# Two layers of masked multi-head cross-attention with residual and layer norm

A Trainium2 kernel in raw Bass, and a series of changes to it. Each change is traced through the code, then its result is given.

The kernel runs 32 units, two layers of 16 batches, through a software pipeline in which phase `t` works on several units at once: scores for `t`, transposed scores for `t - 2`, the output of `t - 3`, and normalisation of `t - 4` and `t - 5`. Queries and keys are split into three bf16 parts, written to DRAM scratch by the Sync queue and read back into `q_stack` and `k_stack`, so that one matmul over 72 rows sums all part products; three further rows subtract the row maximum. The Tensor engine fills eight PSUM banks; the Scalar engine takes exponentials and copies banks out, the Vector engine does maxima, values and normalisation, and Pool does most of the splits, the output bias and the affine steps. Each engine has its own instruction stream with a fixed order of slots, and counted semaphores order everything that crosses engines. `K_PLAN` and `V_PLAN` place the key and value projections of batches 2 to 15 in phases and slots; batches 0 and 1 are projected in the head.

## The inputs

The reference program's inputs, by name, type and shape:

~~~text
x: float32 [16, 128, 256]
ctx_2048: float32 [16, 128, 256]
mask_Bx1xSxS2_ff0: float32 [16, 1, 128, 128]
L0_xattn_Wq: float32 [256, 256]
L0_xattn_bq: float32 [256]
L0_xattn_Wk: float32 [256, 64]
L0_xattn_bk: float32 [64]
L0_xattn_Wv: float32 [256, 64]
L0_xattn_bv: float32 [64]
L0_xattn_Wo: float32 [256, 256]
L0_xattn_bo: float32 [256]
L0_xattn_gamma: float32 [256]
L0_xattn_beta: float32 [256]
L1_xattn_Wq: float32 [256, 256]
L1_xattn_bq: float32 [256]
L1_xattn_Wk: float32 [256, 64]
L1_xattn_bk: float32 [64]
L1_xattn_Wv: float32 [256, 64]
L1_xattn_bv: float32 [64]
L1_xattn_Wo: float32 [256, 256]
L1_xattn_bo: float32 [256]
L1_xattn_gamma: float32 [256]
L1_xattn_beta: float32 [256]
~~~

## The kernel

This version passes the check below.

~~~python
from contextlib import ExitStack
import concourse.bass as bass
import numpy as np
from concourse import mybir
F32 = mybir.dt.float32
BF16 = mybir.dt.bfloat16
I32 = mybir.dt.int32
ALU = mybir.AluOpType
ACT = mybir.ActivationFunctionType
AX = mybir.AxisListType
P = 128
LAYERS, BATCH, L, S, D = 2, 16, 128, 128, 256
HEADS, KV, HD = 32, 8, 8
GROUP = HEADS // KV
KT = D // P
UNITS = LAYERS * BATCH
PARTS = 3
TERM_ROWS = PARTS * HD * PARTS
MAX_ROW = TERM_ROWS
STACK_ROWS = MAX_ROW + PARTS
RING, KEY_RING, PARTS_RING = 4, 3, 8
STORES = 4
STRIPS, PAIR = 4, 2
STRIP = 32
V_COLS = PAIR * (STRIPS * STRIP + HD)
KVD = KV * HD
SCALE = float(HD) ** -0.5
EPS = 1e-6
TWO_ONES = float(np.array([0x3F803F80], np.uint32).view(np.float32)[0])
CONTEXT_LOADS = (((0, 1), None), ((1, 2), None), ((2, 4), None), ((4, 6), 0), ((6, 8), 1), ((8, 12), 2), ((12, 16), 5))
X_T_LOADS = (((0, 1), None), ((1, 2), None), ((2, 4), None), ((4, 8), 1), ((8, 12), 4), ((12, 16), 7))
X_LOADS = (((0, 2), 1), ((2, 5), 2), ((5, 8), 4), ((8, 12), 6), ((12, 16), 9))
ROWS_PHASE, W_O_PHASE, LATER_W_PHASE = 0, 2, 10
K_SLOT, V_SLOT = 5, 3
KV_PLAN = {t: ((2 * t + 2, 2, 2), (2 * t + 3, 5, 5)) for t in range(3)}
K_PLAN = {(t, slot): b for t, plan in KV_PLAN.items() for b, slot, _ in plan}
V_PLAN = {(t, slot): b for t, plan in KV_PLAN.items() for b, _, slot in plan}
for n, late in enumerate(range(8, BATCH)):
    K_PLAN[3 + 3 * (n // 2) + n % 2, K_SLOT] = late
    V_PLAN[4 + 3 * (n // 2) + n % 2, V_SLOT] = late
O_BANK_PHASES = 2
CLEARED = (0, 8, 12, 16)
CLEAR_STEPS = 1 + LAYERS * PAIR
LAST_PHASE = UNITS + 4
def live(u):
    return 0 <= u < UNITS
def first_layer(u):
    return 0 <= u < BATCH
def need(engine, sem, count):
    if count > 0:
        engine.wait_ge(sem, count)
def group_of(loads, b):
    return next(n for n, ((low, high), _) in enumerate(loads) if low <= b < high)
def q_reads(u):
    return max(4 * u - 2, 0)
def keys_of(t):
    return [K_PLAN[t, slot] for slot in range(KV) if (t, slot) in K_PLAN]
def projected(plan, t, slot):
    return 2 + sum((at, s) < (t, slot) for at, s in plan)
def cross_attention(nc, x, x_t, c_t, mask, w_q, w_kv, w_o, b_q, b_k, b_v, rows, out):
    with ExitStack() as ctx:
        def sb(name, shape, dt):
            return ctx.enter_context(nc.sbuf_tensor(name, shape, dt))
        def sem(name):
            return ctx.enter_context(nc.semaphore(name))
        q_scratch = nc.dram_tensor("q_scratch", (UNITS, PARTS, P, KT * L), BF16).ap()
        k_scratch = nc.dram_tensor("k_scratch", (BATCH, PARTS, LAYERS, HD, KV * S), BF16).ap()
        x_sb = sb("x_sb", [P, BATCH, D], F32)
        xT_sb = sb("xT_sb", [P, BATCH, KT, L], F32)
        cT_sb = sb("cT_sb", [P, BATCH, KT, S], F32)
        mask_sb = sb("mask_sb", [P, BATCH, S], F32)
        wq_sb = sb("wq_sb", [P, LAYERS, KT, D], F32)
        wkv_sb = sb("wkv_sb", [P, KT, 2, LAYERS * KVD], F32)
        wo_sb = sb("wo_sb", [P, LAYERS, KT, D], F32)
        bq_sb = sb("bq_sb", [P, LAYERS, KT], F32)
        bq_scaled = sb("bq_scaled", [P, LAYERS, KT], F32)
        bk_sb = sb("bk_sb", [LAYERS * KVD, 1], F32)
        bv_sb = sb("bv_sb", [P, LAYERS, KVD], F32)
        rows_sb = sb("rows_sb", [P, LAYERS, 3, D], F32)
        identf = sb("identf", [P, P], F32)
        qT = sb("qT", [P, 2, KT * L], F32)
        kT = sb("kT", [P, KEY_RING, S], F32)
        q_rest = sb("q_rest", [P, KT * L], F32)
        k_rest = sb("k_rest", [P, S], F32)
        head_q_rest = sb("head_q_rest", [P, L], F32)
        head_k_rest = sb("head_k_rest", [P, S], F32)
        q_parts = sb("q_parts", [P, 2, PARTS, KT * L], BF16)
        k_parts = sb("k_parts", [P, PARTS_RING, PARTS, S], BF16)
        q_stack = sb("q_stack", [P, RING, HEADS, L], BF16)
        k_stack = sb("k_stack", [P, RING, KV, S], BF16)
        row_max = sb("row_max", [P, 2, HEADS], F32)
        max_neg = sb("max_neg", [PARTS * HEADS, L], F32)
        max_rest = sb("max_rest", [HEADS, L], F32)
        max_parts = sb("max_parts", [PARTS * HEADS, 2, L], BF16)
        v_ones = sb("v_ones", [P, LAYERS, BATCH, V_COLS], F32)
        probs = sb("probs", [P, 2, KV, GROUP * L], F32)
        oT_sb = sb("oT_sb", [P, GROUP * L], F32)
        recip = sb("recip", [P, 16, PAIR], F32)
        attn = sb("attn", [P, D], F32)
        attnT = sb("attnT", [P, KT, L], F32)
        x_bo = sb("x_bo", [P, 2, D], F32)
        z = sb("z", [P, D], F32)
        stats = sb("stats", [P, 6], F32)
        mean_var = sb("mean_var", [P, 2], F32)
        var_eps = sb("var_eps", [P, 1], F32)
        minus_half = sb("minus_half", [P, 1], F32)
        rstd = sb("rstd", [P, 1], F32)
        normed = sb("normed", [P, D], F32)
        scaled = sb("scaled", [P, D], F32)
        mask_top = sb("mask_top", [P, 2], F32)
        mask_any = sb("mask_any", [P, 2], F32)
        mask_most = sb("mask_most", [P, 1], F32)
        no_mask_flag = sb("no_mask_flag", [P, 1], I32)
        def bank(name):
            return ctx.enter_context(nc.psum_tensor(name, [P, 512], F32))
        s_bank = [bank("s_bank0"), bank("s_bank1")]
        t_bank = [bank("t_bank0"), bank("t_bank1")]
        oT_bank = bank("oT_bank")
        o_bank = bank("o_bank")
        qk_bank = bank("qk_bank")
        misc_bank = bank("misc_bank")
        weights_loaded = sem("weights_loaded")
        kv_weights_loaded = sem("kv_weights_loaded")
        biases_loaded = sem("biases_loaded")
        bv_loaded = sem("bv_loaded")
        rows_loaded = sem("rows_loaded")
        wo_loaded = sem("wo_loaded")
        later_weights_loaded = sem("later_weights_loaded")
        context_loaded = [sem(f"context_loaded{n}") for n in range(len(CONTEXT_LOADS))]
        x_t_loaded = [sem(f"x_t_loaded{n}") for n in range(len(X_T_LOADS))]
        x_loaded = [sem(f"x_loaded{n}") for n in range(len(X_LOADS))]
        mask_loaded = [sem("mask_loaded0"), sem("mask_loaded1")]
        ident_step = sem("ident_step")
        k_padded = sem("k_padded")
        v_padded = sem("v_padded")
        v_padded_later = sem("v_padded_later")
        bias_scaled = sem("bias_scaled")
        mask_step = sem("mask_step")
        mask_reduced = sem("mask_reduced")
        flag_ready = sem("flag_ready")
        q_projected = sem("q_projected")
        k_projected = sem("k_projected")
        v_projected = sem("v_projected")
        q_read = sem("q_read")
        k_read = sem("k_read")
        v_ready = sem("v_ready")
        head_q_split = sem("head_q_split")
        head_k_split = sem("head_k_split")
        q_split = sem("q_split")
        k_split = sem("k_split")
        q_stored = [sem("q_stored0"), sem("q_stored1")]
        k_stored = [sem(f"k_stored{n}") for n in range(STORES)]
        q_loaded = sem("q_loaded")
        k_loaded = sem("k_loaded")
        scores_ready = sem("scores_ready")
        max_done = sem("max_done")
        maxT_ready = sem("maxT_ready")
        max_negated = sem("max_negated")
        max_split = sem("max_split")
        max_loaded = sem("max_loaded")
        scoresT_ready = sem("scoresT_ready")
        exp_done = sem("exp_done")
        oT_ready = sem("oT_ready")
        oT_copied = sem("oT_copied")
        o_ready = sem("o_ready")
        recip_done = sem("recip_done")
        o_normed = sem("o_normed")
        attnT_ready = sem("attnT_ready")
        attnT_copied = sem("attnT_copied")
        proj_ready = sem("proj_ready")
        x_bo_ready = sem("x_bo_ready")
        norm_step = sem("norm_step")
        rstd_step = sem("rstd_step")
        affine_step = sem("affine_step")
        yT_ready = sem("yT_ready")
        yT_copied = sem("yT_copied")
        y_left = sem("y_left")
        NORM_STEPS = 4
        SPLIT_STEPS = 3
        MAX_STEPS = 4
        def wait_k_split(engine, b):
            if b == 0:
                engine.wait_ge(head_k_split, SPLIT_STEPS)
            else:
                engine.wait_ge(k_split, SPLIT_STEPS * b)
        block = ctx.enter_context(nc.Block())
        @block.sync
        def _(sp):
            def load_context(n):
                (low, high), _ = CONTEXT_LOADS[n]
                sp.dma_start(cT_sb[:, low:high], c_t.rearrange("p (b k) l -> p b k l", b=BATCH)[:, low:high]
                             ).then_inc(context_loaded[n], 16)
            def load_x_t(n):
                (low, high), _ = X_T_LOADS[n]
                sp.dma_start(xT_sb[:, low:high], x_t.rearrange("p (b k) l -> p b k l", b=BATCH)[:, low:high]
                             ).then_inc(x_t_loaded[n], 16)
            def load_x(n):
                (low, high), _ = X_LOADS[n]
                sp.dma_start(x_sb[:, low:high], x[low:high].rearrange("b l d -> l b d")).then_inc(x_loaded[n], 16)
            def store_q(u):
                if u == 0:
                    sp.wait_ge(head_q_split, 2 + SPLIT_STEPS)
                sp.wait_ge(q_split, SPLIT_STEPS * (u + 1))
                sp.dma_start(q_scratch[u].rearrange("a p n -> p a n"), q_parts[:, u % 2]).then_inc(q_stored[u % 2], 16)
            def store_k(b):
                wait_k_split(sp, b)
                need(sp, k_stored[b % STORES], 16 * (b // STORES))
                sp.dma_start(k_scratch[b].rearrange("c a d (h s) -> (a d h) c s", h=KV), k_parts[:, b % PARTS_RING]
                             ).then_inc(k_stored[b % STORES], 16)
            def load_q(u):
                need(sp, scoresT_ready, KV * (u - RING + 1))
                sp.wait_ge(q_stored[u % 2], 16 * (u // 2 + 1))
                need(sp, q_loaded, 16 * u)
                sp.dma_start(q_stack[0:TERM_ROWS, u % RING].rearrange("p h l -> p (h l)"),
                             q_scratch[u].rearrange("a (d h) n -> (a d) (h n)", d=HD).unsqueeze(1)
                             .broadcast_to([PARTS * HD, PARTS, HEADS * L])).then_inc(q_loaded, 16)
            def load_k(u):
                b, layer = u % BATCH, u // BATCH
                if layer == 0:
                    sp.wait_ge(k_stored[b % STORES], 16 * (b // STORES + 1))
                if u == 0:
                    sp.wait_ge(k_padded, 1)
                need(sp, k_loaded, 16 * PARTS * u)
                for part in range(PARTS):
                    sp.dma_start(k_stack[part * HD * PARTS:(part + 1) * HD * PARTS, u % RING].rearrange("p h s -> p (h s)"),
                                 k_scratch[b, :, layer].rearrange("c d n -> d c n")).then_inc(k_loaded, 16)
            def load_max(u):
                sp.wait_ge(max_split, MAX_STEPS * (u + 1))
                need(sp, max_loaded, 16 * u)
                sp.dma_start(q_stack[MAX_ROW:STACK_ROWS, u % RING],
                             max_parts[:, u % 2].rearrange("p (o l) -> p o l", o=1)).then_inc(max_loaded, 16)
            def head():
                sp.dma_start(wq_sb[:, 0], w_q[0].rearrange("(k p) n -> p k n", p=P)).then_inc(weights_loaded, 16)
                load_x_t(0)
                sp.dma_start(wkv_sb[:].rearrange("p k a n -> p k (a n)"),
                             w_kv.rearrange("(k p) n -> p k n", p=P)).then_inc(kv_weights_loaded, 16)
                load_context(0)
                load_x_t(1)
                load_context(1)
                sp.dma_start(bv_sb[:].rearrange("p a n -> p (a n)"), b_v.partition_broadcast(P)).then_inc(bv_loaded, 16)
                store_q(0)
                store_k(0)
                load_q(0)
                load_k(0)
                load_context(2)
                load_x_t(2)
                store_q(1)
                store_k(1)
            def phase(t):
                if live(t + 1):
                    load_q(t + 1)
                    load_k(t + 1)
                for b in keys_of(t - 1):
                    if b != t + 1:
                        store_k(b)
                for n, (_, at) in enumerate(CONTEXT_LOADS):
                    if at == t:
                        load_context(n)
                u = t - 5
                if live(u) and not first_layer(u):
                    sp.wait_ge(affine_step, 2 * (u + 1))
                    sp.dma_start(out[u - BATCH], x_sb[:, u - BATCH]).then_inc(y_left, 16)
                if live(t - 1):
                    load_max(t - 1)
                for n, (_, at) in enumerate(X_T_LOADS):
                    if at == t:
                        load_x_t(n)
                if t == ROWS_PHASE:
                    sp.dma_start(rows_sb[:].rearrange("p a r n -> p (a r n)"),
                                 rows.partition_broadcast(P)).then_inc(rows_loaded, 16)
                for n, (_, at) in enumerate(X_LOADS):
                    if at == t:
                        load_x(n)
                if t == W_O_PHASE:
                    sp.dma_start(wo_sb[:, 0], w_o[0].rearrange("(k p) n -> p k n", p=P)).then_inc(wo_loaded, 16)
                if t == LATER_W_PHASE:
                    sp.dma_start(wq_sb[:, 1], w_q[1].rearrange("(k p) n -> p k n", p=P)).then_inc(later_weights_loaded, 16)
                    sp.dma_start(wo_sb[:, 1], w_o[1].rearrange("(k p) n -> p k n", p=P)).then_inc(later_weights_loaded, 16)
                if live(t + 2):
                    store_q(t + 2)
                for b in keys_of(t):
                    if b == t + 2:
                        store_k(b)
            head()
            for t in range(LAST_PHASE + 1):
                phase(t)
            sp.wait_ge(y_left, 16 * BATCH)
            for n in range(STORES):
                sp.wait_ge(k_stored[n], 16 * BATCH // STORES)
            for n in range(2):
                sp.wait_ge(q_stored[n], 16 * UNITS // 2)
        @block.gpsimd
        def _(pool):
            def split(f, rest, parts, step, done):
                need(pool, step, done)
                nc.gpsimd.tensor_tensor(rest, f, parts[0], ALU.subtract).then_inc(step, 1)
                nc.gpsimd.tensor_tensor(parts[1], f, parts[0], ALU.subtract).then_inc(step, 1)
                pool.wait_ge(step, done + 2)
                nc.gpsimd.tensor_tensor(parts[2], rest, parts[1], ALU.subtract).then_inc(step, 1)
            def split_q(u):
                pool.wait_ge(q_read, q_reads(u + 1))
                n = L if u == 0 else KT * L
                split(qT[:, u % 2, 0:n], q_rest[:, 0:n], [q_parts[:, u % 2, a, 0:n] for a in range(PARTS)],
                      q_split, SPLIT_STEPS * u)
            def split_k(b):
                pool.wait_ge(k_read, 2 * (b + 1))
                split(kT[:, b % KEY_RING], k_rest[:], [k_parts[:, b % PARTS_RING, a] for a in range(PARTS)],
                      k_split, SPLIT_STEPS * (b - 1))
            def split_max(u):
                parts, done = max_parts[:, u % 2], MAX_STEPS * u
                pool.wait_ge(max_negated, u + 1)
                need(pool, max_loaded, 16 * (u - 1))
                nc.gpsimd.tensor_copy(parts, max_neg[:]).then_inc(max_split, 1)
                pool.wait_ge(max_split, done + 1)
                nc.gpsimd.tensor_tensor(max_rest[:], max_neg[0:HEADS], parts[0:HEADS], ALU.subtract).then_inc(max_split, 1)
                pool.wait_ge(max_split, done + 2)
                nc.gpsimd.tensor_tensor(parts[0:2 * HEADS], max_neg[0:2 * HEADS], parts[0:2 * HEADS], ALU.subtract
                                        ).then_inc(max_split, 1)
                pool.wait_ge(max_split, done + 3)
                nc.gpsimd.tensor_tensor(parts[0:HEADS], max_rest[:], parts[0:HEADS], ALU.subtract).then_inc(max_split, 1)
            def add_bias(u):
                layer, b = u // BATCH, u % BATCH
                if u == 0:
                    pool.wait_ge(rows_loaded, 16)
                if layer == 0:
                    pool.wait_ge(x_loaded[group_of(X_LOADS, b)], 16)
                else:
                    pool.wait_ge(affine_step, 2 * (b + 1))
                need(pool, norm_step, NORM_STEPS * (u - 2) + 1)
                nc.gpsimd.tensor_tensor(x_bo[:, u % 2], x_sb[:, b], rows_sb[:, layer, 0], ALU.add).then_inc(x_bo_ready, 1)
            def inverse_deviation(u):
                pool.wait_ge(norm_step, NORM_STEPS * u + 3)
                nc.gpsimd.tensor_scalar(var_eps[:], mean_var[:, 1:2], EPS, None, ALU.add).then_inc(rstd_step, 1)
                pool.wait_ge(rstd_step, 2 * u + 1)
                nc.gpsimd.tensor_tensor(rstd[:], var_eps[:], minus_half[:], ALU.pow).then_inc(rstd_step, 1)
            def affine(u):
                layer, b = u // BATCH, u % BATCH
                pool.wait_ge(norm_step, NORM_STEPS * (u + 1))
                nc.gpsimd.tensor_tensor(scaled[:], normed[:], rows_sb[:, layer, 1], ALU.mult).then_inc(affine_step, 1)
                pool.wait_ge(affine_step, 2 * u + 1)
                pool.wait_ge(x_bo_ready, u + 1)
                nc.gpsimd.tensor_tensor(x_sb[:, b], scaled[:], rows_sb[:, layer, 2], ALU.add).then_inc(affine_step, 1)
            def clear_values(n):
                low, high = CLEARED[n + 1:n + 3]
                nc.gpsimd.memset(v_ones[:, :, low:high], 0.0).then_inc(v_padded_later, 1)
                pool.wait_ge(v_padded_later, n * CLEAR_STEPS + 1)
                for layer in range(LAYERS):
                    for a in range(PAIR):
                        first = a * STRIPS * STRIP + PAIR * HD + a
                        nc.gpsimd.memset(v_ones[:, layer, low:high, first:first + 3 * STRIP + 1:STRIP], 1.0
                                         ).then_inc(v_padded_later, 1)
            def head():
                nc.gpsimd.memset(identf[:], 0.0).then_inc(ident_step, 1)
                nc.gpsimd.memset(minus_half[:], -0.5)
                pool.wait_ge(ident_step, 1)
                nc.gpsimd.affine_select(out=identf[:], in_=identf[:], compare_op=ALU.not_equal, fill=1.0, base=0,
                                        pattern=[[-1, P]], channel_multiplier=1).then_inc(ident_step, 1)
                clear_values(0)
                clear_values(1)
                split_q(0)
                pool.wait_ge(mask_step, 2)
                nc.gpsimd.partition_all_reduce(mask_any[:], mask_top[:], P, bass.bass_isa.ReduceOp.max
                                               ).then_inc(mask_reduced, 1)
                split_q(1)
                split_k(1)
            def phase(t):
                if live(t - 5):
                    affine(t - 5)
                if live(t - 1):
                    split_max(t - 1)
                if live(t - 4):
                    inverse_deviation(t - 4)
                if live(t - 3):
                    add_bias(t - 3)
                if live(t + 2):
                    split_q(t + 2)
                for slot in range(KV):
                    if (t, slot) in K_PLAN:
                        split_k(K_PLAN[t, slot])
            head()
            for t in range(LAST_PHASE + 1):
                phase(t)
        @block.scalar
        def _(act):
            def exp(u, kv):
                act.wait_ge(scoresT_ready, KV * u + kv + 1)
                if kv == 0:
                    need(act, oT_ready, u - 1)
                nc.scalar.activation(probs[:, u % 2, kv], t_bank[kv % 2][:], ACT.Exp).then_inc(exp_done, 1)
            def read_q(u, k, bank):
                layer = u // BATCH
                act.wait_ge(q_projected, 1 if u == 0 else 2 * (u + 1))
                if k == 0 and u >= 2:
                    act.wait_ge(q_split, SPLIT_STEPS * (u - 1))
                    act.wait_ge(q_stored[u % 2], 16 * (u // 2))
                    if u == 2:
                        act.wait_ge(head_q_split, 2 + SPLIT_STEPS)
                for q in (qT[:, u % 2, k * L:(k + 1) * L], q_parts[:, u % 2, 0, k * L:(k + 1) * L]):
                    nc.scalar.activation(q, bank[:, k * L:(k + 1) * L], ACT.Identity,
                                         bias=bq_scaled[:, layer, k:k + 1], scale=SCALE).then_inc(q_read, 1)
            def read_k(b, source):
                act.wait_ge(k_projected, b + 1)
                if b >= KEY_RING:
                    wait_k_split(act, b - KEY_RING)
                if b >= PARTS_RING:
                    act.wait_ge(k_stored[b % STORES], 16 * ((b - PARTS_RING) // STORES + 1))
                for k in (kT[:, b % KEY_RING], k_parts[:, b % PARTS_RING, 0]):
                    nc.scalar.activation(k, source[:, 0:S], ACT.Identity, bias=bk_sb[:, 0:1]).then_inc(k_read, 1)
            def copy_oT(u):
                act.wait_ge(oT_ready, u + 1)
                need(act, o_ready, u)
                nc.scalar.activation(oT_sb[:], oT_bank[:], ACT.Copy).then_inc(oT_copied, 1)
            def copy_attnT(u):
                act.wait_ge(attnT_ready, u + 1)
                need(act, proj_ready, u)
                nc.scalar.activation(attnT[:], o_bank[:, 0:D].rearrange("p (k l) -> p k l", k=KT),
                                     ACT.Copy).then_inc(attnT_copied, 1)
            def copy_yT(u):
                act.wait_ge(yT_ready, u + 1)
                nc.scalar.activation(xT_sb[:, u], qk_bank[:, 0:D].rearrange("p (k l) -> p k l", k=KT),
                                     ACT.Copy).then_inc(yT_copied, 1)
            def head():
                act.dma_start(bq_sb[:], b_q).then_inc(biases_loaded, 16)
                act.dma_start(bk_sb[:], b_k).then_inc(biases_loaded, 16)
                act.wait_ge(biases_loaded, 32)
                nc.scalar.activation(bq_scaled[:], bq_sb[:], ACT.Copy, scale=SCALE).then_inc(bias_scaled, 1)
                for n in range(2):
                    low, high = n * BATCH // 2, (n + 1) * BATCH // 2
                    act.dma_start(mask_sb[:, low:high], mask[low:high].rearrange("b o l s -> l (b o) s")
                                  ).then_inc(mask_loaded[n], 16)
                act.wait_ge(bias_scaled, 1)
                read_q(0, 0, t_bank[0])
                read_k(0, qk_bank)
                read_q(1, 0, o_bank)
                read_q(1, 1, o_bank)
                read_k(1, oT_bank)
            def phase(t):
                def slot(kv):
                    if live(t - 2):
                        exp(t - 2, kv)
                    if kv == 1 and first_layer(t - 6):
                        copy_yT(t - 6)
                    if kv == 2 and live(t - 3):
                        copy_oT(t - 3)
                    if kv in (4, 5) and live(t + 2):
                        read_q(t + 2, kv - 4, qk_bank)
                    if kv == 6 and live(t - 3):
                        copy_attnT(t - 3)
                    if t <= O_BANK_PHASES:
                        if (t, kv) in K_PLAN:
                            read_k(K_PLAN[t, kv], o_bank)
                    elif kv == KV - 1 and (t, K_SLOT) in K_PLAN:
                        read_k(K_PLAN[t, K_SLOT], misc_bank)
                for kv in range(KV):
                    slot(kv)
            head()
            for t in range(LAST_PHASE + 1):
                phase(t)
        @block.vector
        def _(dve):
            def maximum(u, kv):
                dve.wait_ge(scores_ready, KV * u + kv + 1)
                if kv == 0:
                    need(dve, maxT_ready, u - 1)
                nc.vector.tensor_reduce(row_max[:, u % 2, GROUP * kv:GROUP * (kv + 1)],
                                        s_bank[kv % 2][:].rearrange("p (g s) -> p g s", g=GROUP),
                                        AX.X, ALU.max).then_inc(max_done, 1)
            def negate_max(u):
                dve.wait_ge(maxT_ready, u + 1)
                need(dve, max_split, MAX_STEPS * u)
                nc.vector.tensor_scalar(max_neg[:], misc_bank[0:PARTS * HEADS, 0:L], -1.0, None,
                                        ALU.mult).then_inc(max_negated, 1)
            def normalise(u):
                o = o_bank[:].rearrange("p (n c) -> p n c", c=STRIP)
                dve.wait_ge(o_ready, u + 1)
                nc.vector.reciprocal(recip[:], o[:, :, PAIR * HD:PAIR * (HD + 1)]).then_inc(recip_done, 1)
                dve.wait_ge(recip_done, u + 1)
                need(dve, attnT_ready, u)
                nc.vector.tensor_tensor(attn[:].rearrange("p (n a d) -> p n a d", a=PAIR, d=HD),
                                        o[:, :, 0:PAIR * HD].rearrange("p n (a d) -> p n a d", a=PAIR),
                                        recip[:].unsqueeze(3).broadcast_to([P, 16, PAIR, HD]),
                                        ALU.mult).then_inc(o_normed, 1)
            def add_input(u):
                dve.wait_ge(proj_ready, u + 1)
                dve.wait_ge(x_bo_ready, u + 1)
                need(dve, norm_step, NORM_STEPS * u)
                nc.vector.tensor_tensor(z[:], o_bank[:, 0:D], x_bo[:, u % 2], ALU.add).then_inc(norm_step, 1)
            def moments(u):
                done = NORM_STEPS * u
                dve.wait_ge(norm_step, done + 1)
                nc.vector.bn_stats(stats[:], z[:]).then_inc(norm_step, 1)
                dve.wait_ge(norm_step, done + 2)
                nc.vector.bn_aggr(mean_var[:], stats[:]).then_inc(norm_step, 1)
            def standardise(u):
                dve.wait_ge(rstd_step, 2 * (u + 1))
                need(dve, affine_step, 2 * u - 1)
                nc.vector.tensor_scalar(normed[:], z[:], mean_var[:, 0:1], rstd[:, 0:1],
                                        ALU.subtract, ALU.mult).then_inc(norm_step, 1)
            def values(b, source):
                dve.wait_ge(v_projected, b + 1)
                for n in range(2):
                    if b == CLEARED[n + 1]:
                        dve.wait_ge(v_padded_later, (n + 1) * CLEAR_STEPS)
                for layer in range(LAYERS):
                    to = v_ones[:, layer, b].rearrange("p (a x) -> p a x", a=PAIR)[:, :, 0:STRIPS * STRIP]
                    nc.vector.tensor_tensor(
                        to.rearrange("p a (j c) -> p a j c", c=STRIP)[:, :, :, 0:HD],
                        source[:, layer * KVD:(layer + 1) * KVD].rearrange("p (a j d) -> p a j d", a=PAIR, d=HD),
                        bv_sb[:, layer].rearrange("p (a j d) -> p a j d", a=PAIR, d=HD),
                        ALU.add).then_inc(v_ready, 1)
            def clear_values():
                nc.vector.memset(v_ones[:, :, CLEARED[0]:CLEARED[1]], 0.0).then_inc(v_padded, 1)
                dve.wait_ge(v_padded, 1)
                for layer in range(LAYERS):
                    for a in range(PAIR):
                        first = a * STRIPS * STRIP + PAIR * HD + a
                        nc.vector.memset(v_ones[:, layer, CLEARED[0]:CLEARED[1], first:first + 3 * STRIP + 1:STRIP], 1.0
                                         ).then_inc(v_padded, 1)
            def head_query():
                q = qT[:, 0, L:2 * L]
                parts = [q_parts[:, 0, a, L:2 * L] for a in range(PARTS)]
                dve.wait_ge(bias_scaled, 1)
                dve.wait_ge(q_projected, 2)
                nc.vector.tensor_scalar(q, t_bank[1][:, L:2 * L], SCALE, bq_scaled[:, 0, 1:2],
                                        ALU.mult, ALU.add).then_inc(head_q_split, 1)
                dve.wait_ge(head_q_split, 1)
                nc.vector.tensor_copy(parts[0], q).then_inc(head_q_split, 1)
                dve.wait_ge(head_q_split, 2)
                nc.vector.tensor_tensor(head_q_rest[:], q, parts[0], ALU.subtract).then_inc(head_q_split, 1)
                nc.vector.tensor_tensor(parts[1], q, parts[0], ALU.subtract).then_inc(head_q_split, 1)
                dve.wait_ge(head_q_split, 4)
                nc.vector.tensor_tensor(parts[2], head_q_rest[:], parts[1], ALU.subtract).then_inc(head_q_split, 1)
            def head_key():
                parts = [k_parts[:, 0, a] for a in range(PARTS)]
                dve.wait_ge(k_read, 2)
                nc.vector.tensor_tensor(head_k_rest[:], kT[:, 0], parts[0], ALU.subtract).then_inc(head_k_split, 1)
                nc.vector.tensor_tensor(parts[1], kT[:, 0], parts[0], ALU.subtract).then_inc(head_k_split, 1)
                dve.wait_ge(head_k_split, 2)
                nc.vector.tensor_tensor(parts[2], head_k_rest[:], parts[1], ALU.subtract).then_inc(head_k_split, 1)
            def head():
                clear_values()
                head_query()
                head_key()
                nc.vector.memset(k_stack[64:96].rearrange("p r h l -> p (r h l)").bitcast(F32), TWO_ONES
                                 ).then_inc(k_padded, 1)
                dve.wait_ge(bv_loaded, 16)
                dve.wait_ge(v_padded, CLEAR_STEPS)
                values(0, misc_bank)
                for n in range(2):
                    dve.wait_ge(mask_loaded[n], 16)
                    nc.vector.tensor_reduce(mask_top[:, n:n + 1], mask_sb[:, n * BATCH // 2:(n + 1) * BATCH // 2],
                                            AX.XY, ALU.max, apply_absolute_value=True).then_inc(mask_step, 1)
                values(1, s_bank[1])
                dve.wait_ge(mask_reduced, 1)
                nc.vector.tensor_tensor(mask_most[:], mask_any[:, 0:1], mask_any[:, 1:2], ALU.max).then_inc(mask_step, 1)
                dve.wait_ge(mask_step, 3)
                nc.vector.tensor_scalar(no_mask_flag[:], mask_most[:], 0.0, None, ALU.is_equal).then_inc(flag_ready, 1)
            def phase(t):
                def slot(kv):
                    if kv == 5 and live(t - 3):
                        normalise(t - 3)
                    if live(t):
                        maximum(t, kv)
                    if kv == 1 and live(t - 1):
                        negate_max(t - 1)
                    if kv == 1 and live(t - 4):
                        add_input(t - 4)
                    if kv == 2 and live(t - 4):
                        moments(t - 4)
                    if kv == 6 and live(t - 4):
                        standardise(t - 4)
                    if (t, kv - 1) in V_PLAN:
                        values(V_PLAN[t, kv - 1], misc_bank)
                for kv in range(KV):
                    slot(kv)
            head()
            for t in range(LAST_PHASE + 1):
                phase(t)
        @block.tensor
        def _(pe):
            def scores(u, kv, masked):
                n, r = KV * u + kv, u % RING
                if kv == 0:
                    pe.wait_ge(q_loaded, 16 * (u + 1))
                    pe.wait_ge(k_loaded, 16 * PARTS * (u + 1))
                if n == 1:
                    pe.wait_ge(v_ready, 2 * LAYERS)
                need(pe, max_done, n - 1)
                for g in range(GROUP):
                    mm = nc.tensor.matmul(s_bank[kv % 2][:, g * S:(g + 1) * S],
                                          q_stack[0:TERM_ROWS, r, GROUP * kv + g], k_stack[0:TERM_ROWS, r, kv],
                                          start=(g == 0), stop=(g == GROUP - 1 and not masked), skip_group_check=True)
                if masked:
                    mm = nc.tensor.matmul(s_bank[kv % 2][:].rearrange("p (g s) -> p g s", g=GROUP), identf[:],
                                          mask_sb[:, u % BATCH].unsqueeze(1).broadcast_to([P, GROUP, S]),
                                          start=False, stop=True, skip_group_check=True)
                mm.then_inc(scores_ready, 1)
            def scoresT(u, kv, masked):
                n, r = KV * u + kv, u % RING
                if kv == 0:
                    pe.wait_ge(max_loaded, 16 * (u + 1))
                need(pe, exp_done, n - 1)
                mm = nc.tensor.matmul(t_bank[kv % 2][:], k_stack[0:STACK_ROWS, r, kv],
                                      q_stack[0:STACK_ROWS, r, GROUP * kv:GROUP * (kv + 1)],
                                      start=True, stop=not masked)
                if masked:
                    mm = nc.tensor.matmul(t_bank[kv % 2][:].rearrange("p (g l) -> p g l", g=GROUP),
                                          mask_sb[:, u % BATCH], identf[:].unsqueeze(1).broadcast_to([P, GROUP, L]),
                                          start=False, stop=True)
                mm.then_inc(scoresT_ready, 1)
            def query(u, n, bank, first):
                layer, b = u // BATCH, u % BATCH
                for k in range(KT):
                    mm = nc.tensor.matmul(bank[:, n * L:(n + 1) * L], wq_sb[:, layer, k, n * P:(n + 1) * P],
                                          xT_sb[:, b, k], start=(first and k == 0), stop=(k == KT - 1),
                                          skip_group_check=True)
                mm.then_inc(q_projected, 1)
            def key(b, bank):
                for k in range(KT):
                    mm = nc.tensor.matmul(bank[:, 0:S], wkv_sb[:, k, 0], cT_sb[:, b, k],
                                          start=(k == 0), stop=(k == KT - 1))
                mm.then_inc(k_projected, 1)
            def value(b, bank):
                for k in range(KT):
                    mm = nc.tensor.matmul(bank[:, 0:LAYERS * KVD], cT_sb[:, b, k], wkv_sb[:, k, 1],
                                          start=(k == 0), stop=(k == KT - 1))
                mm.then_inc(v_projected, 1)
            def project_q(u, n):
                layer, b = u // BATCH, u % BATCH
                if n == 0:
                    if u > 2:
                        pe.wait_ge(q_read, q_reads(u))
                    need(pe, yT_copied, min(u - 7, BATCH))
                    if u == BATCH:
                        pe.wait_ge(later_weights_loaded, 32)
                    if layer == 0:
                        pe.wait_ge(x_t_loaded[group_of(X_T_LOADS, b)], 16)
                    else:
                        pe.wait_ge(yT_copied, b + 1)
                    if u == 2:
                        pe.wait_ge(k_read, 2)
                query(u, n, qk_bank, n == 0)
            def project_k(b, t):
                pe.wait_ge(context_loaded[group_of(CONTEXT_LOADS, b)], 16)
                pe.wait_ge(k_read, 2 * b)
                if t <= O_BANK_PHASES:
                    pe.wait_ge(q_read, q_reads(2))
                    key(b, o_bank)
                else:
                    pe.wait_ge(max_negated, t)
                    pe.wait_ge(v_ready, LAYERS * projected(V_PLAN, t, K_SLOT))
                    key(b, misc_bank)
            def project_v(b, t, slot):
                need(pe, max_negated, t)
                if t > O_BANK_PHASES:
                    pe.wait_ge(k_read, 2 * projected(K_PLAN, t, slot))
                pe.wait_ge(v_ready, LAYERS * b)
                value(b, misc_bank)
            def transpose_max(u):
                pe.wait_ge(max_done, KV * (u + 1))
                need(pe, max_negated, u)
                pe.wait_ge(k_read, 2 * projected(K_PLAN, u + 1, 0))
                pe.wait_ge(v_ready, LAYERS * projected(V_PLAN, u + 1, 0))
                for a in range(PARTS):
                    mm = nc.tensor.matmul(misc_bank[a * HEADS:(a + 1) * HEADS, 0:L], row_max[:, u % 2], identf[:],
                                          start=True, stop=True)
                mm.then_inc(maxT_ready, 1)
            def probs_v(u, a):
                pe.wait_ge(exp_done, KV * u + STRIPS * (a + 1))
                if a == 0:
                    need(pe, oT_copied, u)
                    if u == 0:
                        pe.wait_ge(k_read, 4)
                    if first_layer(u):
                        pe.wait_ge(v_ready, LAYERS * (u + 1))
                for j in range(STRIPS):
                    kv = a * STRIPS + j
                    mm = nc.tensor.matmul(oT_bank[STRIP * j:STRIP * (j + 1)],
                                          v_ones[:, u // BATCH, u % BATCH, kv * STRIP:(kv + 1) * STRIP],
                                          probs[:, u % 2, kv], start=(a == 0), stop=(a == PAIR - 1))
                if a == PAIR - 1:
                    mm.then_inc(oT_ready, 1)
            def transpose_o(u):
                pe.wait_ge(oT_copied, u + 1)
                need(pe, norm_step, NORM_STEPS * (u - 1) + 1)
                pe.wait_ge(k_read, 2 * projected(K_PLAN, O_BANK_PHASES + 1, 0))
                for g in range(GROUP):
                    mm = nc.tensor.transpose(o_bank[:, g * P:(g + 1) * P], oT_sb[:, g * L:(g + 1) * L], identf[:])
                mm.then_inc(o_ready, 1)
            def transpose_attn(u):
                pe.wait_ge(o_normed, u + 1)
                for k in range(KT):
                    mm = nc.tensor.transpose(o_bank[:, k * L:(k + 1) * L], attn[:, k * P:(k + 1) * P], identf[:])
                mm.then_inc(attnT_ready, 1)
            def project_out(u):
                pe.wait_ge(attnT_copied, u + 1)
                if u == 0:
                    pe.wait_ge(wo_loaded, 16)
                for k in range(KT):
                    mm = nc.tensor.matmul(o_bank[:, 0:D], attnT[:, k], wo_sb[:, u // BATCH, k],
                                          start=(k == 0), stop=(k == KT - 1))
                mm.then_inc(proj_ready, 1)
            def transpose_y(u):
                pe.wait_ge(affine_step, 2 * (u + 1))
                pe.wait_ge(q_read, q_reads(u + 8))
                for k in range(KT):
                    mm = nc.tensor.transpose(qk_bank[:, k * L:(k + 1) * L], x_sb[:, u, k * P:(k + 1) * P], identf[:])
                mm.then_inc(yT_ready, 1)
            def head():
                pe.wait_ge(weights_loaded, 16)
                pe.wait_ge(x_t_loaded[0], 16)
                for n in range(KT):
                    query(0, n, t_bank[n], True)
                pe.wait_ge(kv_weights_loaded, 16)
                pe.wait_ge(context_loaded[0], 16)
                key(0, qk_bank)
                value(0, misc_bank)
                pe.wait_ge(x_t_loaded[1], 16)
                for n in range(KT):
                    query(1, n, o_bank, n == 0)
                pe.wait_ge(context_loaded[1], 16)
                key(1, oT_bank)
                value(1, s_bank[1])
            def phase(t, masked):
                def slot(kv):
                    if live(t):
                        scores(t, kv, masked)
                    if live(t - 2):
                        scoresT(t - 2, kv, masked)
                    if (t, kv) in K_PLAN:
                        project_k(K_PLAN[t, kv], t)
                    if (t, kv) in V_PLAN:
                        project_v(V_PLAN[t, kv], t, kv)
                slot(0)
                if first_layer(t - 6):
                    transpose_y(t - 6)
                if live(t - 4):
                    project_out(t - 4)
                slot(1)
                if live(t - 1):
                    transpose_max(t - 1)
                if live(t - 3):
                    probs_v(t - 3, 1)
                slot(2)
                if live(t + 2):
                    project_q(t + 2, 0)
                slot(3)
                if live(t + 2):
                    project_q(t + 2, 1)
                slot(4)
                if live(t - 3):
                    transpose_o(t - 3)
                slot(5)
                slot(6)
                if live(t - 2):
                    probs_v(t - 2, 0)
                if live(t - 3):
                    transpose_attn(t - 3)
                slot(7)
            head()
            pe.wait_ge(ident_step, 2)
            pe.wait_ge(flag_ready, 1)
            no_mask = pe.value_load(no_mask_flag[0:1, 0:1])
            with pe.If(no_mask):
                for t in range(LAST_PHASE + 1):
                    phase(t, False)
            with pe.Else():
                for t in range(LAST_PHASE + 1):
                    phase(t, True)
def kernel(**inputs):
    import concourse.bacc as bacc
    from concourse.bass_utils import run_bass_kernel_spmd
    def both(name):
        return [np.asarray(inputs[f"L{n}_xattn_{name}"]) for n in range(LAYERS)]
    q_order = np.arange(D).reshape(HEADS // 2, 2, HD).transpose(1, 2, 0).reshape(-1)
    k_order = np.arange(KVD).reshape(KV, HD).T.reshape(-1)
    o_order = np.arange(D).reshape(PAIR, STRIPS, GROUP, HD).transpose(2, 1, 0, 3).reshape(-1)
    x, context = np.asarray(inputs["x"]), np.asarray(inputs["ctx_2048"])
    def features_first(a):
        return a.reshape(BATCH, L, KT, P).transpose(3, 0, 2, 1).reshape(P, BATCH * KT, L)
    arrays = {
        "x": x,
        "x_t": features_first(x),
        "c_t": features_first(context),
        "mask": np.asarray(inputs["mask_Bx1xSxS2_ff0"]),
        "w_q": np.stack([w[:, q_order] for w in both("Wq")]),
        "w_kv": np.concatenate([w[:, k_order] for w in both("Wk")] + both("Wv"), axis=1),
        "w_o": np.stack([w[o_order] for w in both("Wo")]),
        "b_q": np.stack([b[q_order].reshape(KT, P) for b in both("bq")]).transpose(2, 0, 1),
        "b_k": np.concatenate([b[k_order] for b in both("bk")])[:, None],
        "b_v": np.concatenate(both("bv")),
        "rows": np.stack([np.concatenate(r) for r in zip(both("bo"), both("gamma"), both("beta"))]).reshape(-1),
    }
    nc = bacc.Bacc("TRN2", target_bir_lowering=False, num_devices=1)
    arrays = {name: np.ascontiguousarray(a) for name, a in arrays.items()}
    args = [nc.dram_tensor(name, a.shape, mybir.dt.from_np(a.dtype), kind="ExternalInput").ap()
            for name, a in arrays.items()]
    result = nc.dram_tensor("result", (BATCH, L, D), F32, kind="ExternalOutput").ap()
    cross_attention(nc, *args, result)
    done = run_bass_kernel_spmd(nc, [arrays], core_ids=[0])
    return done.results[0]["result"]
~~~

## The check

Each version is built for the chip and then run in the instruction-level simulator with its race detector on. The run must end, and the outputs must be finite and agree with the reference within bounds. A version can fail by a data race (a PSUM bank conflict among them), a semaphore race, a deadlock, NaN or inf, wrong values, a read of memory that it has not written, or a refusal by the build. The simulator fills memory that was never written with NaN and refuses most reads of bytes that still belong to an earlier tile.

## Change 1, to the kernel above

~~~diff
--- before.py
+++ after.py
@@ -27,19 +27,20 @@
 SCALE = float(HD) ** -0.5
 EPS = 1e-6
 TWO_ONES = float(np.array([0x3F803F80], np.uint32).view(np.float32)[0])
-CONTEXT_LOADS = (((0, 1), None), ((1, 2), None), ((2, 4), None), ((4, 6), 0), ((6, 8), 1), ((8, 12), 2), ((12, 16), 5))
+CONTEXT_LOADS = (((0, 1), None), ((1, 2), None), ((2, 5), None), ((5, 8), 0), ((8, 11), 1), ((11, 16), 3))
 X_T_LOADS = (((0, 1), None), ((1, 2), None), ((2, 4), None), ((4, 8), 1), ((8, 12), 4), ((12, 16), 7))
 X_LOADS = (((0, 2), 1), ((2, 5), 2), ((5, 8), 4), ((8, 12), 6), ((12, 16), 9))
 ROWS_PHASE, W_O_PHASE, LATER_W_PHASE = 0, 2, 10
-K_SLOT, V_SLOT = 5, 3
-KV_PLAN = {t: ((2 * t + 2, 2, 2), (2 * t + 3, 5, 5)) for t in range(3)}
+K_SLOT, V_SLOT = 3, 5
+KV_PLAN = {0: ((2, 2, 2), (3, 4, 4), (4, 6, 6)), 1: ((5, 2, 2), (6, 4, 4), (7, 6, 6)),
+           2: ((8, 2, 2), (9, 4, 4), (10, 6, 6))}
 K_PLAN = {(t, slot): b for t, plan in KV_PLAN.items() for b, slot, _ in plan}
 V_PLAN = {(t, slot): b for t, plan in KV_PLAN.items() for b, _, slot in plan}
-for n, late in enumerate(range(8, BATCH)):
-    K_PLAN[3 + 3 * (n // 2) + n % 2, K_SLOT] = late
-    V_PLAN[4 + 3 * (n // 2) + n % 2, V_SLOT] = late
+for n, late in enumerate(range(11, BATCH)):
+    K_PLAN[4 + 2 * n, K_SLOT] = late
+    V_PLAN[5 + 2 * n, V_SLOT] = late
 O_BANK_PHASES = 2
-CLEARED = (0, 8, 12, 16)
+CLEARED = (0, 4, 8, 12, 16)
 CLEAR_STEPS = 1 + LAYERS * PAIR
 LAST_PHASE = UNITS + 4
 def live(u):
@@ -53,8 +54,6 @@
     return next(n for n, ((low, high), _) in enumerate(loads) if low <= b < high)
 def q_reads(u):
     return max(4 * u - 2, 0)
-def keys_of(t):
-    return [K_PLAN[t, slot] for slot in range(KV) if (t, slot) in K_PLAN]
 def projected(plan, t, slot):
     return 2 + sum((at, s) < (t, slot) for at, s in plan)
 def cross_attention(nc, x, x_t, c_t, mask, w_q, w_kv, w_o, b_q, b_k, b_v, rows, out):
@@ -250,18 +249,15 @@
                 if live(t + 1):
                     load_q(t + 1)
                     load_k(t + 1)
-                for b in keys_of(t - 1):
-                    if b != t + 1:
-                        store_k(b)
-                for n, (_, at) in enumerate(CONTEXT_LOADS):
-                    if at == t:
-                        load_context(n)
                 u = t - 5
                 if live(u) and not first_layer(u):
                     sp.wait_ge(affine_step, 2 * (u + 1))
                     sp.dma_start(out[u - BATCH], x_sb[:, u - BATCH]).then_inc(y_left, 16)
                 if live(t - 1):
                     load_max(t - 1)
+                for n, (_, at) in enumerate(CONTEXT_LOADS):
+                    if at == t:
+                        load_context(n)
                 for n, (_, at) in enumerate(X_T_LOADS):
                     if at == t:
                         load_x_t(n)
@@ -278,9 +274,9 @@
                     sp.dma_start(wo_sb[:, 1], w_o[1].rearrange("(k p) n -> p k n", p=P)).then_inc(later_weights_loaded, 16)
                 if live(t + 2):
                     store_q(t + 2)
-                for b in keys_of(t):
-                    if b == t + 2:
-                        store_k(b)
+                for slot in range(KV):
+                    if (t, slot) in K_PLAN:
+                        store_k(K_PLAN[t, slot])
             head()
             for t in range(LAST_PHASE + 1):
                 phase(t)
@@ -363,6 +359,7 @@
                                                ).then_inc(mask_reduced, 1)
                 split_q(1)
                 split_k(1)
+                clear_values(2)
             def phase(t):
                 if live(t - 5):
                     affine(t - 5)
@@ -438,8 +435,8 @@
                 def slot(kv):
                     if live(t - 2):
                         exp(t - 2, kv)
-                    if kv == 1 and first_layer(t - 6):
-                        copy_yT(t - 6)
+                    if kv == 1 and first_layer(t - 5):
+                        copy_yT(t - 5)
                     if kv == 2 and live(t - 3):
                         copy_oT(t - 3)
                     if kv in (4, 5) and live(t + 2):
@@ -498,7 +495,7 @@
                                         ALU.subtract, ALU.mult).then_inc(norm_step, 1)
             def values(b, source):
                 dve.wait_ge(v_projected, b + 1)
-                for n in range(2):
+                for n in range(3):
                     if b == CLEARED[n + 1]:
                         dve.wait_ge(v_padded_later, (n + 1) * CLEAR_STEPS)
                 for layer in range(LAYERS):
@@ -538,11 +535,11 @@
                 dve.wait_ge(head_k_split, 2)
                 nc.vector.tensor_tensor(parts[2], head_k_rest[:], parts[1], ALU.subtract).then_inc(head_k_split, 1)
             def head():
+                nc.vector.memset(k_stack[64:96].rearrange("p r h l -> p (r h l)").bitcast(F32), TWO_ONES
+                                 ).then_inc(k_padded, 1)
                 clear_values()
                 head_query()
                 head_key()
-                nc.vector.memset(k_stack[64:96].rearrange("p r h l -> p (r h l)").bitcast(F32), TWO_ONES
-                                 ).then_inc(k_padded, 1)
                 dve.wait_ge(bv_loaded, 16)
                 dve.wait_ge(v_padded, CLEAR_STEPS)
                 values(0, misc_bank)
@@ -630,7 +627,7 @@
                 if n == 0:
                     if u > 2:
                         pe.wait_ge(q_read, q_reads(u))
-                    need(pe, yT_copied, min(u - 7, BATCH))
+                    need(pe, yT_copied, min(u - 6, BATCH))
                     if u == BATCH:
                         pe.wait_ge(later_weights_loaded, 32)
                     if layer == 0:
@@ -702,7 +699,7 @@
                 mm.then_inc(proj_ready, 1)
             def transpose_y(u):
                 pe.wait_ge(affine_step, 2 * (u + 1))
-                pe.wait_ge(q_read, q_reads(u + 8))
+                pe.wait_ge(q_read, q_reads(u + 7))
                 for k in range(KT):
                     mm = nc.tensor.transpose(qk_bank[:, k * L:(k + 1) * L], x_sb[:, u, k * P:(k + 1) * P], identf[:])
                 mm.then_inc(yT_ready, 1)
@@ -732,8 +729,8 @@
                     if (t, kv) in V_PLAN:
                         project_v(V_PLAN[t, kv], t, kv)
                 slot(0)
-                if first_layer(t - 6):
-                    transpose_y(t - 6)
+                if first_layer(t - 5):
+                    transpose_y(t - 5)
                 if live(t - 4):
                     project_out(t - 4)
                 slot(1)
~~~

The change replans key and value projection, context loads and clears, issues each `store_k` in its key's phase, and moves `transpose_y` and `copy_yT` one phase earlier. Two things are to be checked: whether the `q_read` and `yT_copied` counts match the new order of uses of `qk_bank`, and whether `store_k` can wait on `k_split` in that phase without blocking work it depends on.

In phase `t` the Tensor engine runs `transpose_y(t - 5)` behind slot 0 and `project_q(t + 2, 0)` behind slot 2, both into `qk_bank`. The last projection before `transpose_y(u)` is that of unit `u + 6`; `q_reads(u + 7)`, or 4(u + 7) - 2, counts the Scalar reads of units 0 to `u + 6`. Before `project_q(u)` stands `transpose_y(u - 7)`, and `min(u - 6, BATCH)` counts copies 0 to `u - 7`. Scalar runs `copy_yT(t - 5)` after `exp(t - 2, 1)`, whose `scoresT` is in slot 1, ahead of the wait. `transpose_y(t - 5)` also waits for `affine(t - 5)`, the first step of Pool's phase `t`, whose `norm_step` count comes from `standardise` in Vector's phase `t - 1`. The counts match and can be reached.

`store_k` now stands last in Sync's phase `t`, waiting on `split_k`, which needs `read_k` of the same phase; for late keys that is slot 7, behind `exp(t - 2, 7)`. Tensor's phase `t` needs from Sync only `q_loaded` and `k_loaded` for unit `t`, `max_loaded` for `t - 2`, and context, `x_t` and weight loads, all issued in phase `t - 1` or earlier. Scalar and Pool in phase `t` likewise need only stores and loads that Sync issued in earlier phases. So the work behind `k_split` never needs a later Sync instruction, and each key is stored before the phase `b - 1` that loads it.

Verdict: it passes the check.

Result: the version passed the check.

## Change 2, to the kernel above

~~~diff
--- before.py
+++ after.py
@@ -31,7 +31,7 @@
 X_T_LOADS = (((0, 1), None), ((1, 2), None), ((2, 4), None), ((4, 8), 1), ((8, 12), 4), ((12, 16), 7))
 X_LOADS = (((0, 2), 1), ((2, 5), 2), ((5, 8), 4), ((8, 12), 6), ((12, 16), 9))
 ROWS_PHASE, W_O_PHASE, LATER_W_PHASE = 0, 2, 10
-K_SLOT, V_SLOT = 5, 3
+K_SLOT, V_SLOT = 3, 5
 KV_PLAN = {t: ((2 * t + 2, 2, 2), (2 * t + 3, 5, 5)) for t in range(3)}
 K_PLAN = {(t, slot): b for t, plan in KV_PLAN.items() for b, slot, _ in plan}
 V_PLAN = {(t, slot): b for t, plan in KV_PLAN.items() for b, _, slot in plan}
~~~

The change swaps `K_SLOT` and `V_SLOT`, so late keys are projected at slot 3 and late values at slot 5. Two things are to be checked: whether the `k_read` count that `project_v` awaits at slot 5 can be reached before the Tensor engine issues slot 7, and whether `misc_bank` is always read out before the next `key`, `value` or `transpose_max` overwrites it.

In phase 4 the plans now hold key 9 at slot 3 and value 8 at slot 5. `project_v(8, 4, 5)` waits `k_read` for `2 * projected(K_PLAN, t, slot)`: 2 head keys, 6 from phases 0 to 2, one at (3, 3) and one at (4, 3) make 10, so 20. Keys 0 to 8 give 18. The last two come from `read_k(9)`, which Scalar runs only at `kv == KV - 1`, slot 7. On its way it meets `exp(2, 6)`, which waits for `scoresT_ready` 8·2 + 6 + 1 = 23. Tensor has issued `scoresT(2, 0)` to `scoresT(2, 5)`, a count of 22; the 23rd is in slot 6, behind `project_v` in the same stream.

As for `misc_bank`, `project_v` awaits `max_negated` 4, the `k_read` count and `v_ready` 16; `project_k` and `transpose_max` await the matching counts. Every earlier content is read out before it is overwritten, so no overwrite goes unguarded.

That guard is what closes the circle: Tensor waits for `read_k(9)`, which stands behind `exp(2, 6)`, which waits for Tensor's slot 6. Neither can move, and the kernel deadlocks in phase 4.

Verdict: it deadlocks.

Result: the version deadlocked.

~~~text
DeadlockException: Deadlock detected!
simulate(): machine quiescent with 8 timeline(s) still parked — deadlock:
  Core 0: PE waits for ACT, ACT waits for PE.
  The program has branches, so an instruction said to be still to come may never run.
  Core 0: PE is stuck at I-4321 (EventSemaphore, just before kernel.py:625): k_read (Sem139) is 18 and must be >= 20. ACT I-1713 (Activation, kernel.py:408) would add 1, but comes 5 instructions after I-1704, where ACT is stuck; 13 more instructions would add to it.
  Core 0: ACT is stuck at I-1704 (Activation, kernel.py:389): scoresT_ready (Sem159) is 22 and must be >= 23. PE I-4330 (Matmult, kernel.py:603) would add 1, but comes 7 instructions after I-4321, where PE is stuck; 489 more instructions would add to it.
[cut]
~~~

## Change 3, on top of change 1

~~~diff
--- before.py
+++ after.py
@@ -54,6 +54,8 @@
     return next(n for n, ((low, high), _) in enumerate(loads) if low <= b < high)
 def q_reads(u):
     return max(4 * u - 2, 0)
+def keys_of(t):
+    return [K_PLAN[t, slot] for slot in range(KV) if (t, slot) in K_PLAN]
 def projected(plan, t, slot):
     return 2 + sum((at, s) < (t, slot) for at, s in plan)
 def cross_attention(nc, x, x_t, c_t, mask, w_q, w_kv, w_o, b_q, b_k, b_v, rows, out):
@@ -435,8 +437,8 @@
                 def slot(kv):
                     if live(t - 2):
                         exp(t - 2, kv)
-                    if kv == 1 and first_layer(t - 5):
-                        copy_yT(t - 5)
+                    if kv == 1 and first_layer(t - 6):
+                        copy_yT(t - 6)
                     if kv == 2 and live(t - 3):
                         copy_oT(t - 3)
                     if kv in (4, 5) and live(t + 2):
@@ -627,7 +629,7 @@
                 if n == 0:
                     if u > 2:
                         pe.wait_ge(q_read, q_reads(u))
-                    need(pe, yT_copied, min(u - 6, BATCH))
+                    need(pe, yT_copied, min(u - 7, BATCH))
                     if u == BATCH:
                         pe.wait_ge(later_weights_loaded, 32)
                     if layer == 0:
@@ -699,7 +701,7 @@
                 mm.then_inc(proj_ready, 1)
             def transpose_y(u):
                 pe.wait_ge(affine_step, 2 * (u + 1))
-                pe.wait_ge(q_read, q_reads(u + 7))
+                pe.wait_ge(q_read, q_reads(u + 8))
                 for k in range(KT):
                     mm = nc.tensor.transpose(qk_bank[:, k * L:(k + 1) * L], x_sb[:, u, k * P:(k + 1) * P], identf[:])
                 mm.then_inc(yT_ready, 1)
@@ -729,8 +731,8 @@
                     if (t, kv) in V_PLAN:
                         project_v(V_PLAN[t, kv], t, kv)
                 slot(0)
-                if first_layer(t - 5):
-                    transpose_y(t - 5)
+                if first_layer(t - 6):
+                    transpose_y(t - 6)
                 if live(t - 4):
                     project_out(t - 4)
                 slot(1)
~~~

The change moves `transpose_y` and `copy_yT` back to unit `t - 6`, adjusts the `yT_copied` and `q_read` counts by one unit, and defines `keys_of` again. Two things are to be checked: whether those counts match the order in which `transpose_y` and `project_q` use `qk_bank`, and whether `xT_sb` holds each copied unit before the second layer's `project_q` reads it.

In phase `t` the Tensor stream now has `transpose_y(t - 6)` behind slot 0 and `project_q(t + 2, 0)` behind slot 2. Take phase 6: `transpose_y(0)` follows `project_q(7)` of phase 5 and waits for `q_reads(8)`, 30, which is 2 reads of unit 0 and 4 each of units 1 to 7. `project_q(8)` comes next and waits for `yT_copied` `min(u - 7, BATCH)`, 1, the copy of unit 0. Scalar issues `copy_yT(0)` in its phase 6, slot 1, behind `exp(4, 1)`; `scoresT(4, 1)` and `transpose_y(0)` both stand ahead of Tensor's wait. Each use of `qk_bank` follows the read of the one before, and no wait is circular.

`copy_yT(u)` writes `xT_sb[:, u]` in phase `u + 6`. The second layer's `project_q(16 + b)` runs in phase `14 + b` and asks `pe.wait_ge(yT_copied, b + 1)`, which counts the copies of batches 0 to `b`, issued in order on one engine. Batch 15 is copied in phase 21 and read in phase 29. The first layer's own read of the slot stands before `yT_ready` in the Tensor stream, so the copy cannot overtake it.

`keys_of` is defined and called nowhere.

Verdict: it passes the check.

Result: the version passed the check.

## Change 4, on top of change 1

~~~diff
--- before.py
+++ after.py
@@ -435,8 +435,8 @@
                 def slot(kv):
                     if live(t - 2):
                         exp(t - 2, kv)
-                    if kv == 1 and first_layer(t - 5):
-                        copy_yT(t - 5)
+                    if kv == 1 and first_layer(t - 6):
+                        copy_yT(t - 6)
                     if kv == 2 and live(t - 3):
                         copy_oT(t - 3)
                     if kv in (4, 5) and live(t + 2):
@@ -495,7 +495,7 @@
                                         ALU.subtract, ALU.mult).then_inc(norm_step, 1)
             def values(b, source):
                 dve.wait_ge(v_projected, b + 1)
-                for n in range(3):
+                for n in range(2):
                     if b == CLEARED[n + 1]:
                         dve.wait_ge(v_padded_later, (n + 1) * CLEAR_STEPS)
                 for layer in range(LAYERS):
~~~

The change moves the Scalar engine's `copy_yT` to unit `t - 6` and shortens the loop of `v_padded_later` waits in `values` to two ranges. Two things are to be checked: whether the `yT_copied` count that `project_q` awaits can be reached before `read_q` needs that projection, and whether the Pool's clear of `v_ones` for batches 12 to 15 is ordered before `values` writes them.

The Tensor stream still runs `transpose_y(t - 5)`, and `project_q(u, 0)` still waits for `yT_copied` `min(u - 6, BATCH)`. In phase 5 it issues `transpose_y(0)` behind slot 0, slots 1 and 2, and then `project_q(7, 0)`, which needs a count of 1. The only line that adds to it is `copy_yT(0)`, which Scalar now issues at `first_layer(t - 6)`, in phase 6, slot 1. In phase 5 Scalar runs `exp(3, 0)` to `exp(3, 2)` on the 27 `scoresT` that Tensor has issued. `exp(3, 3)` needs `scoresT_ready` 8·3 + 3 + 1 = 28, which is slot 3, behind `project_q(7, 0)`. Tensor waits for Scalar's phase 6, Scalar waits for Tensor's slot 3, and `read_q(7, 0)` in slot 4 is never reached. The circle is closed.

In `values`, `range(2)` leaves the waits of 5 at batch 4 and 10 at batch 8; the wait of 15 for batches 12 to 15 is gone, so their direct order behind Pool's `clear_values(2)` is lost. `V_PLAN[7, 5]` puts batch 12 in phase 7, however. The deadlock in phase 5 stops every engine before that write.

Verdict: it deadlocks.

Result: the version deadlocked.

~~~text
DeadlockException: Deadlock detected!
simulate(): machine quiescent with 10 timeline(s) still parked — deadlock:
  Core 0: ACT waits for PE, PE waits for ACT.
  The program has branches, so an instruction said to be still to come may never run.
  Core 0: ACT is stuck at I-1741 (Activation, kernel.py:386): scoresT_ready (Sem158) is 27 and must be >= 28. PE I-4422 (Matmult, kernel.py:600) would add 1, but comes 7 instructions after I-4413, where PE is stuck; 484 more instructions would add to it.
  Core 0: PE is stuck at I-4413 (EventSemaphore, just before kernel.py:611): yT_copied (Sem173) is 0 and must be >= 1. ACT I-1767 (Activation, kernel.py:417) would add 1, but comes 15 instructions after I-1741, where ACT is stuck; 15 more instructions would add to it.
[cut]
~~~

## Change 5, on top of change 3

~~~diff
--- before.py
+++ after.py
@@ -27,7 +27,7 @@
 SCALE = float(HD) ** -0.5
 EPS = 1e-6
 TWO_ONES = float(np.array([0x3F803F80], np.uint32).view(np.float32)[0])
-CONTEXT_LOADS = (((0, 1), None), ((1, 2), None), ((2, 5), None), ((5, 8), 0), ((8, 11), 1), ((11, 16), 3))
+CONTEXT_LOADS = (((0, 1), None), ((1, 2), None), ((2, 5), None), ((5, 8), None), ((8, 11), 0), ((11, 16), 1))
 X_T_LOADS = (((0, 1), None), ((1, 2), None), ((2, 4), None), ((4, 8), 1), ((8, 12), 4), ((12, 16), 7))
 X_LOADS = (((0, 2), 1), ((2, 5), 2), ((5, 8), 4), ((8, 12), 6), ((12, 16), 9))
 ROWS_PHASE, W_O_PHASE, LATER_W_PHASE = 0, 2, 10
@@ -54,8 +54,6 @@
     return next(n for n, ((low, high), _) in enumerate(loads) if low <= b < high)
 def q_reads(u):
     return max(4 * u - 2, 0)
-def keys_of(t):
-    return [K_PLAN[t, slot] for slot in range(KV) if (t, slot) in K_PLAN]
 def projected(plan, t, slot):
     return 2 + sum((at, s) < (t, slot) for at, s in plan)
 def cross_attention(nc, x, x_t, c_t, mask, w_q, w_kv, w_o, b_q, b_k, b_v, rows, out):
@@ -247,19 +245,20 @@
                 load_x_t(2)
                 store_q(1)
                 store_k(1)
+                load_context(3)
             def phase(t):
                 if live(t + 1):
                     load_q(t + 1)
                     load_k(t + 1)
+                for n, (_, at) in enumerate(CONTEXT_LOADS):
+                    if at == t:
+                        load_context(n)
                 u = t - 5
                 if live(u) and not first_layer(u):
                     sp.wait_ge(affine_step, 2 * (u + 1))
                     sp.dma_start(out[u - BATCH], x_sb[:, u - BATCH]).then_inc(y_left, 16)
                 if live(t - 1):
                     load_max(t - 1)
-                for n, (_, at) in enumerate(CONTEXT_LOADS):
-                    if at == t:
-                        load_context(n)
                 for n, (_, at) in enumerate(X_T_LOADS):
                     if at == t:
                         load_x_t(n)
~~~

The change issues the later context loads sooner, one in the Sync head and two in phases 0 and 1 ahead of `load_max`, and deletes `keys_of`. Two things are to be checked: whether each `CONTEXT_LOADS` group is loaded exactly once and without waiting on a `project_k` that needs it, and whether no call of `keys_of` remains in the Sync engine's `phase`.

`CONTEXT_LOADS` now has six groups, each with its own semaphore. The Sync head issues groups 0, 1, 2 and the new `load_context(3)`; their phase is `None`, which no `t` equals. Group 4 goes out in phase 0 and group 5 in phase 1, so each loads once. A load itself has no wait, so only what stands ahead of it in the stream matters. Group 3 follows `store_q(1)` and `store_k(1)`, which need head work alone. Group 4 follows `load_q(1)` and `load_k(1)`, which need those stores. Group 5 follows phase 0's `store_k` of keys 2 to 4, whose `project_k` waits on group 2, and `load_k(2)`. Keys 5 to 7 are projected in phase 1, 8 to 10 in phase 2 and 11 in phase 4, each behind a group already issued or issued without needing that key. No wait turns back on itself, and `project_v` follows its batch's `project_k` on the same engine.

In the version it starts from, Sync's `phase` stores keys by `if (t, slot) in K_PLAN:` and `store_k(K_PLAN[t, slot])`. That loop reads `K_PLAN` directly and is the only place where `phase` stores keys, so deleting `keys_of` leaves no call to an undefined name.

Verdict: it passes the check.

Result: the version passed the check.
